# Attention layer: the probability–value product split into a high and a low pass on the tensor engine, with the low-part subtraction moved one key tile later on the vector engine

A Trainium2 kernel in raw Bass, reviewed for correctness before it was run.

## The reference

~~~python
import numpy as np
import jax
import jax.numpy as jnp
def _softmax(x, axis=-1):
    return jax.nn.softmax(x, axis=axis)
def _gelu(x):
    return jax.nn.gelu(x, approximate=True)
def _silu(x):
    return jax.nn.silu(x)
def _sigmoid(x):
    return jax.nn.sigmoid(x)
def _layernorm(x, axis=-1, eps=1e-5):
    m = jnp.mean(x, axis=axis, keepdims=True)
    v = jnp.var(x, axis=axis, keepdims=True)
    return (x - m) / jnp.sqrt(v + eps)
def _scatter_add(tgt, idx, src, axis=0):
    return tgt.at[idx].add(src)
def _segment_sum(src, seg, n):
    return jax.ops.segment_sum(src, seg, n)
kernel_name = 'mk_conv_seq_d2_conv_nchw512_101b3e'
def setup_inputs(seed: int = 0):
    np.random.seed(seed)
    _w = jnp.asarray
    def _rec_inputs():
        import jax
        import jax.numpy as jnp
        _gk = jax.random.key(seed)
        x = -0.0002928 + 1 * jax.random.normal(jax.random.fold_in(_gk, 1), (8, 512, 32, 32), jnp.float32)
        return x
    x = _rec_inputs()
    def _L0_conv_setup():
        import jax, jax.numpy as jnp
        import numpy as np
        NUM_HEADS = 8
        HEAD_DIM = 64
        GROUPS = 32
        EPS = 1e-05
        def _group_norm(x, w, b):
            B, C, H, W = x.shape
            xg = x.reshape(B, GROUPS, C // GROUPS, H, W)
            mu = xg.mean(axis=(2, 3, 4), keepdims=True)
            var = xg.var(axis=(2, 3, 4), keepdims=True)
            xn = ((xg - mu) * jax.lax.rsqrt(var + EPS)).reshape(B, C, H, W)
            return xn * w[None, :, None, None] + b[None, :, None, None]
        key = jax.random.key(seed)
        ks = jax.random.split(key, 7)
        B, C, H, W = (8, 512, 32, 32)
        x = jax.random.normal(ks[0], (B, C, H, W), dtype=jnp.float32)
        gn_w = jnp.ones((C,), dtype=jnp.float32)
        gn_b = jnp.zeros((C,), dtype=jnp.float32)
        qkv_w = jax.random.normal(ks[1], (3 * C, C), dtype=jnp.float32) * (1.0 / np.sqrt(C))
        qkv_b = jnp.zeros((3 * C,), dtype=jnp.float32)
        proj_w = jax.random.normal(ks[2], (C, C), dtype=jnp.float32) * (1.0 / np.sqrt(C))
        proj_b = jnp.zeros((C,), dtype=jnp.float32)
        return {'x': x, 'gn_w': gn_w, 'gn_b': gn_b, 'qkv_w': qkv_w, 'qkv_b': qkv_b, 'proj_w': proj_w, 'proj_b': proj_b}
    _L0_conv_all = _L0_conv_setup()
    _L0_conv_in = {k: v for k, v in _L0_conv_all.items() if k in ('gn_w', 'gn_b', 'qkv_w', 'qkv_b', 'proj_w', 'proj_b', )}
    del _L0_conv_all
    def _L1_conv_setup():
        import jax, jax.numpy as jnp
        import numpy as np
        K_TOP = 256
        LN_EPS = 1e-05
        def _layer_norm(x, w, b, eps=LN_EPS):
            m = x.mean(-1, keepdims=True)
            v = x.var(-1, keepdims=True)
            return (x - m) / jnp.sqrt(v + eps) * w + b
        key = jax.random.key(seed)
        ks = jax.random.split(key, 5)
        B, C, H, W = (16, 512, 48, 48)
        s = 1.0 / np.sqrt(C)
        x = jax.random.normal(ks[0], (B, C, H, W), jnp.float32)
        wq = jax.random.normal(ks[1], (C, C), jnp.float32) * s
        wk = jax.random.normal(ks[2], (C, C), jnp.float32) * s
        wv = jax.random.normal(ks[3], (C, C), jnp.float32) * s
        wo = jax.random.normal(ks[4], (C, C), jnp.float32) * s
        ln_w = jnp.ones((C,), jnp.float32)
        ln_b = jnp.zeros((C,), jnp.float32)
        return {'x': x, 'wq': wq, 'wk': wk, 'wv': wv, 'wo': wo, 'ln_w': ln_w, 'ln_b': ln_b}
    _L1_conv_all = _L1_conv_setup()
    _L1_conv_in = {k: v for k, v in _L1_conv_all.items() if k in ('wq', 'wk', 'wv', 'wo', 'ln_w', 'ln_b', )}
    del _L1_conv_all
    return {
        "x": x,
        "L0_conv_gn_w": _L0_conv_in["gn_w"],
        "L0_conv_gn_b": _L0_conv_in["gn_b"],
        "L0_conv_qkv_w": _L0_conv_in["qkv_w"],
        "L0_conv_qkv_b": _L0_conv_in["qkv_b"],
        "L0_conv_proj_w": _L0_conv_in["proj_w"],
        "L0_conv_proj_b": _L0_conv_in["proj_b"],
        "L1_conv_wq": _L1_conv_in["wq"],
        "L1_conv_wk": _L1_conv_in["wk"],
        "L1_conv_wv": _L1_conv_in["wv"],
        "L1_conv_wo": _L1_conv_in["wo"],
        "L1_conv_ln_w": _L1_conv_in["ln_w"],
        "L1_conv_ln_b": _L1_conv_in["ln_b"],
    }
def reference(x, L0_conv_gn_w, L0_conv_gn_b, L0_conv_qkv_w, L0_conv_qkv_b, L0_conv_proj_w, L0_conv_proj_b, L1_conv_wq, L1_conv_wk, L1_conv_wv, L1_conv_wo, L1_conv_ln_w, L1_conv_ln_b):
    import jax
    import jax.numpy as jnp
    def _L0_conv_ref(x, gn_w, gn_b, qkv_w, qkv_b, proj_w, proj_b):
        import jax, jax.numpy as jnp
        import numpy as np
        NUM_HEADS = 8
        HEAD_DIM = 64
        GROUPS = 32
        EPS = 1e-05
        def _group_norm(x, w, b):
            B, C, H, W = x.shape
            xg = x.reshape(B, GROUPS, C // GROUPS, H, W)
            mu = xg.mean(axis=(2, 3, 4), keepdims=True)
            var = xg.var(axis=(2, 3, 4), keepdims=True)
            xn = ((xg - mu) * jax.lax.rsqrt(var + EPS)).reshape(B, C, H, W)
            return xn * w[None, :, None, None] + b[None, :, None, None]
        B, C, H, W = x.shape
        N = H * W
        h = _group_norm(x, gn_w, gn_b)
        hf = h.reshape(B, C, N)
        qkv = jnp.einsum('oc,bcn->bon', qkv_w, hf) + qkv_b[None, :, None]
        qkv = qkv.reshape(B, 3, NUM_HEADS, HEAD_DIM, N)
        q, k, v = (qkv[:, 0], qkv[:, 1], qkv[:, 2])
        attn = jnp.einsum('bhdi,bhdj->bhij', q, k) * HEAD_DIM ** (-0.5)
        attn = jax.nn.softmax(attn, axis=-1)
        out = jnp.einsum('bhij,bhdj->bhdi', attn, v)
        out = out.reshape(B, C, N)
        out = jnp.einsum('oc,bcn->bon', proj_w, out) + proj_b[None, :, None]
        return x + out.reshape(B, C, H, W)
    def _L1_conv_ref(x, wq, wk, wv, wo, ln_w, ln_b):
        import jax, jax.numpy as jnp
        import numpy as np
        K_TOP = 256
        LN_EPS = 1e-05
        def _layer_norm(x, w, b, eps=LN_EPS):
            m = x.mean(-1, keepdims=True)
            v = x.var(-1, keepdims=True)
            return (x - m) / jnp.sqrt(v + eps) * w + b
        B, C, H, W = x.shape
        N = H * W
        k_actual = min(K_TOP, N)
        scale = C ** (-0.5)
        xf = x.reshape(B, C, N)
        q = jnp.einsum('oc,bcn->bon', wq, xf)
        kk = jnp.einsum('oc,bcn->bon', wk, xf)
        v = jnp.einsum('oc,bcn->bon', wv, xf)
        importance = jnp.nan_to_num(jnp.sum(xf * xf, axis=1), nan=0.0, posinf=0.0, neginf=0.0)
        _, topk_idx = jax.lax.top_k(importance, k_actual)
        idx = topk_idx[:, None, :]
        q_sel = jnp.take_along_axis(q, jnp.broadcast_to(idx, (B, C, k_actual)), axis=2).transpose(0, 2, 1)
        k_sel = jnp.take_along_axis(kk, jnp.broadcast_to(idx, (B, C, k_actual)), axis=2).transpose(0, 2, 1)
        v_sel = jnpp_take = jnp.take_along_axis(v, jnp.broadcast_to(idx, (B, C, k_actual)), axis=2).transpose(0, 2, 1)
        q_sel = _layer_norm(q_sel, ln_w, ln_b)
        k_sel = _layer_norm(k_sel, ln_w, ln_b)
        attn = jnp.einsum('bic,bjc->bij', q_sel, k_sel) * scale
        attn = jnp.nan_to_num(attn, nan=0.0, posinf=0.0, neginf=0.0)
        attn = jnp.clip(attn, -80.0, 80.0)
        attn = jax.nn.softmax(attn, axis=-1)
        attn = jnp.nan_to_num(attn, nan=0.0, posinf=0.0, neginf=0.0)
        attended = jnp.einsum('bij,bjc->bic', attn, v_sel)
        bi = jnp.arange(B)[:, None, None]
        ci = jnp.arange(C)[None, :, None]
        out = v.at[bi, ci, idx].set(attended.transpose(0, 2, 1))
        out = jnp.einsum('oc,bcn->bon', wo, out).reshape(B, C, H, W)
        return x + out
    def _gn(v, G=32, eps=1e-5):
        B_, C_, H_, W_ = v.shape
        g = v.reshape(B_, G, C_ // G, H_, W_)
        m = jnp.mean(g, axis=(2, 3, 4), keepdims=True)
        s = jnp.var(g, axis=(2, 3, 4), keepdims=True)
        return ((g - m) / jnp.sqrt(s + eps)).reshape(v.shape)
    def _ln_c(v, eps=1e-6):
        m = jnp.mean(v, axis=1, keepdims=True)
        s = jnp.var(v, axis=1, keepdims=True)
        return (v - m) / jnp.sqrt(s + eps)
    def _ln_t(v, eps=1e-5):
        m = jnp.mean(v, axis=-1, keepdims=True)
        s = jnp.var(v, axis=-1, keepdims=True)
        return (v - m) / jnp.sqrt(s + eps)
    def _to_tokens(v):
        B_, C_, H_, W_ = v.shape
        return v.reshape(B_, C_, H_ * W_).transpose(0, 2, 1)
    def _from_tokens(t, like):
        B_, C_, H_, W_ = like.shape
        return t.transpose(0, 2, 1).reshape(B_, C_, H_, W_)
    x = _L0_conv_ref(x, L0_conv_gn_w, L0_conv_gn_b, L0_conv_qkv_w, L0_conv_qkv_b, L0_conv_proj_w, L0_conv_proj_b)
    x = _L1_conv_ref(x, L1_conv_wq, L1_conv_wk, L1_conv_wv, L1_conv_wo, L1_conv_ln_w, L1_conv_ln_b)
    return x
_drawn_inputs = setup_inputs
def setup_inputs(seed=0):
    import zlib
    import numpy as np
    out = dict(_drawn_inputs(seed))
    spreads = {'L0_conv_gn_w': (1.0, 0.2),
     'L0_conv_gn_b': (0.0, 0.1),
     'L0_conv_qkv_b': (0.0, 0.1),
     'L0_conv_proj_b': (0.0, 0.1),
     'L1_conv_ln_w': (1.0, 0.6),
     'L1_conv_ln_b': (0.0, 0.8)}
    factors = {}
    for name, (base, spread) in spreads.items():
        noise = np.random.default_rng([zlib.crc32(name.encode()), seed]).standard_normal(out[name].shape)
        drawn = base * np.exp(spread * noise) if base else spread * noise
        out[name] = jnp.asarray(drawn.astype(out[name].dtype))
    for name, factor in factors.items():
        out[name] = (out[name] * factor).astype(out[name].dtype)
    return out
~~~

## The kernel before

This version passed the check below.

Parts that the change does not touch are left out, as marked.

~~~python
from contextlib import ExitStack
import numpy as np
import concourse.bass as bass
from concourse import mybir
ALU = mybir.AluOpType
ACT = mybir.ActivationFunctionType
F32 = mybir.dt.float32
F32R = mybir.dt.float32r
AX_X = mybir.AxisListType.X
P = 128
HALF = 512
BATCH, C, N = 8, 512, 1024
CT = C // P
NT = N // P
HEADS, HD = 8, 64
PAIRS = HEADS // 2
GROUP = C // 32
GN_EPS = 1e-5
ATT_SCALE = HD ** -0.5
class Plan:
    def __init__(self, start, *phases):
        self.start, self.phases = start, phases
# ... lines 23 to 28 left out
class Tally:
# ... lines 30 to 41 left out
    def after_previous(self, phase, b, key):
# ... lines 43 to 47 left out
        return self.before(phase, b) - back
    def value(self, phase, b, key, previous):
        return self.after_previous(phase, b, key) if previous else self.after(phase, b, key)
    def back(self, phase, key, k=1, same=lambda w: True):
        own = self.phases[phase]
        found = [(False, w) for w in reversed(own[:own.index(key)]) if same(w)]
# ... lines 54 to 68 left out
UNITS = dict(pro=[("v", 0), ("q", 0), ("k", 0), ("vt", 0)], first=batch_order(False, True),
# ... lines 70 to 77 left out
PIECE_SLOT = {"v": lambda n: 0, "q": lambda n: 1, "k": lambda n: 2, "o": lambda t: (t + 3) % 4}
RAW_SLOT = {"v": lambda n: 0, "q": lambda n: 1, "k": lambda n: 0, "o": lambda t: (t + 1) % 2}
def attention_layer(nc, x, w_pieces, bias_half, bias_v, bias_o, gn_wb, x1, consts):
    ident, gmat, s_const = consts
    with ExitStack() as ctx:
        def sb(name, shape, dt=F32):
            return ctx.enter_context(nc.sbuf_tensor(name, shape, dt))
        def sem(name):
            return ctx.enter_context(nc.semaphore(name))
# ... lines 87 to 107 left out
        bh = sb("bias_qk", [HD, 3 * HEADS])
        bv = sb("bias_v", [P, PAIRS])
        bo = sb("bias_o", [P, CT])
        gwb = sb("gn_weight_bias", [P, 2, CT])
        bst = sb("bn_parts", [P, 2, 6])
        mv = sb("mean_var", [P, CT, 2])
        carry = sb("carry", [P, 1])
        carry_p = sb("carry_pool", [P, 2])
        gs = sb("gn_small", [P, 8, CT])
        ring = ctx.enter_context(nc.psum_tensor("ring", [P, 2, N], F32))
        pmax = ctx.enter_context(nc.psum_tensor("pmax", [P, N], F32))
        pv = ctx.enter_context(nc.psum_tensor("pv", [P, N], F32))
        s_unit, s_max, s_rows, s_pv, s_pfree, s_gmm = (
            sem(n) for n in ("s_unit", "s_max", "s_rows", "s_pv", "s_pfree", "s_gmm"))
        s_ph, s_p32, s_qkh, s_v32, s_vh, s_mrow, s_nd, s_oh, s_hh, s_h32 = (
            sem(n) for n in ("s_ph", "s_p32", "s_qkh", "s_v32", "s_vh", "s_mrow", "s_nd", "s_oh", "s_hh", "s_h32"))
        s_pl, s_mx, s_qkl, s_vl, s_x1, s_rec, s_on, s_bn, s_mv, s_gst, s_gab, s_dset = (
            sem(n) for n in ("s_pl", "s_mx", "s_qkl", "s_vl", "s_x1", "s_rec", "s_on", "s_bn", "s_mv", "s_gst",
                             "s_gab", "s_dset"))
        s_wh, s_wl, s_ol, s_hl, s_rstd = (sem(n) for n in ("s_wh", "s_wl", "s_ol", "s_hl", "s_rstd"))
        s_raw = [sem(f"s_raw{i}") for i in range(2)]
        s_xin = [sem(f"s_xin{i}") for i in range(CT)]
        s_xout = [sem(f"s_xout{i}") for i in range(CT)]
        s_par, s_carry = sem("s_par"), sem("s_carry")
        unit = tally(lambda u: True)
        is_at = lambda u: u[0] == "at"
# ... lines 134 to 157 left out
        def _(pe):
            mm = nc.tensor.matmul
            def free(ph_, b, u):
                n = UNITS[ph_].index(u)
                prev, w = unit.back(ph_, u, 2)
                if w is not None:
                    if w[0] == "at":
                        pe.wait_ge(s_p32, at.value(ph_, b, w, prev))
                    elif w[0] == "v":
                        pe.wait_ge(s_v32, vv.value(ph_, b, w, prev))
                    elif w[0] == "vt":
                        pe.wait_ge(s_vl, vt.value(ph_, b, w, prev))
                    elif w[0] == "o":
                        pe.wait_ge(s_x1, oo.value(ph_, b, w, prev))
                    else:
                        pe.wait_ge(s_qkl, qk.value(ph_, b, w, prev))
                return ring[:, n % 2, :]
            def project(ph_, b, u, high, low, last_channels=lambda: None):
# ... lines 176 to 178 left out
                for c in range(CT):
# ... lines 180 to 182 left out
                    for i, (w, a) in enumerate(((w1, high), (w1, low), (w2, high))):
                        for n in range(2):
                            last = mm(out[:, n * HALF:(n + 1) * HALF], w, a[:, c, n * HALF:(n + 1) * HALF],
                                      start=(c == 0 and i == 0), stop=(c == CT - 1 and i == 2))
                last.then_inc(s_unit, 1)
            def turn_v(ph_, b, p):
                out = free(ph_, b, ("vt", p))
                pe.wait_ge(s_v32, vv.after(ph_, b, ("v", p)))
                for j in range(NT):
                    last = nc.tensor.transpose(out[:, j * P:(j + 1) * P], v32[:, j * P:(j + 1) * P], ident[:, :])
                last.then_inc(s_unit, 1)
            def first_pair_ready(ph_, b):
                pe.wait_ge(s_hl, tiles.after(ph_, b, CT - 1))
                pe.wait_ge(s_hh, tiles.after(ph_, b, CT - 1))
            def qk_ready(ph_, b, h):
                prev = h < 2
                pe.wait_ge(s_qkl, qk.value(ph_, b, ("k", h // 2), prev))
            def take_max(ph_, b, h, i):
                if i == 0:
# ... lines 202 to 209 left out
                for n in range(2):
                    last = mm(pmax[:, n * HALF:(n + 1) * HALF], q1[:, s, i * P:(i + 1) * P],
                              k1[:, s, n * HALF:(n + 1) * HALF], start=True, stop=True)
                last.then_inc(s_max, 1)
            def max_rows(ph_, b, h):
                pe.wait_ge(s_mx, maxes.after(ph_, b, (h, NT - 1)))
                for i in range(NT):
                    last = nc.tensor.transpose(pmax[0:1, i * P:(i + 1) * P], mcol[:, h % 2, i:i + 1], ident[:, :])
                last.then_inc(s_rows, 1)
            def scores(ph_, b, h, j):
                out = free(ph_, b, ("at", h, j))
                s = slot_of(h)
                keys = slice(j * P, (j + 1) * P)
                for n in range(2):
                    mm(out[:, n * HALF:(n + 1) * HALF], k1[:, s, keys], q1[:, s, n * HALF:(n + 1) * HALF],
                       start=True, stop=False)
                if j == 0:
                    pe.wait_ge(s_mrow, rows.after(ph_, b, h))
                for n in range(2):
                    last = mm(out[:, n * HALF:(n + 1) * HALF], k2[0:HD + 1, s, keys],
                              q2[0:HD + 1, s, n * HALF:(n + 1) * HALF], start=False, stop=True)
                last.then_inc(s_unit, 1)
            def weigh(ph_, b, h, j):
                if j == 0:
                    if h > 0:
                        pe.wait_ge(s_nd, heads.after(ph_, b, h - 1))
                    elif ph_ != "first":
                        pe.wait_ge(s_nd, heads.after_previous(ph_, b, HEADS - 1))
                    pe.wait_ge(s_vl, vt.value(ph_, b, ("vt", h // 2), h < 2))
                    pe.wait_ge(s_vh, vt.value(ph_, b, ("vt", h // 2), h < 2))
                a = h % 2
                w1 = v1[:, (h // 2) % 2, j, a:a + 2, :].rearrange("p a d -> p (a d)")
                w2 = v2[:, (h // 2) % 2, j, a:a + 2, :].rearrange("p a d -> p (a d)")
                r = j % 2
                pe.wait_ge(s_ph, at.after(ph_, b, ("at", h, j)))
                for i, (w, a_) in enumerate(((w1, ph), (w2, ph), (w1, pl))):
                    if i == 2:
                        pe.wait_ge(s_pl, at.after(ph_, b, ("at", h, j)))
                    for n in range(2):
                        last = mm(pv[:, n * HALF:(n + 1) * HALF], w, a_[:, r, n * HALF:(n + 1) * HALF],
                                  start=(j == 0 and i == 0), stop=(j == NT - 1 and i == 2))
                last.then_inc(s_pfree, 1)
            def group_sums(ph_, b, i):
                if i == 0:
                    pe.wait_ge(s_mv, tiles.after(ph_, b, CT - 1))
                    if ph_ != "pro":
                        pe.wait_ge(s_mrow, rows.after(ph_, b, HEADS - 1))
                    src = mv[:, :, 0]
                else:
                    pe.wait_ge(s_gst, gst.after(ph_, b, "esum"))
                    src = gs[:, 3, :]
                mm(pmax[:, i * 8:i * 8 + CT], gmat[:, :], src, start=True, stop=True).then_inc(s_gmm, 1)
            def attention_block(ph_, b, h, h_max, pending):
                for j in range(NT):
                    if h_max is not None:
                        take_max(ph_, b, h_max, j)
                    scores(ph_, b, h, j)
                    if j > 0:
                        weigh(ph_, b, h, j - 1)
                    elif pending is not None:
                        weigh(ph_, b, pending, NT - 1)
                    if h == HEADS - 1 and ph_ != "last" and j in (0, 2):
                        group_sums(ph_, b, j // 2)
                if h_max is not None:
                    max_rows(ph_, b, h_max)
            def pair_projections(ph_, b, p, pending):
                project(ph_, b, ("v", p), hh, hl)
                if pending is not None:
                    weigh(ph_, b, pending, NT - 1)
                project(ph_, b, ("q", p), hh, hl)
                project(ph_, b, ("k", p), hh, hl)
                turn_v(ph_, b, p)
            def output(ph_, b, t, with_max):
                def last_pair():
                    if t == 0:
                        pe.wait_ge(s_oh, pairs.after_previous(ph_, b, PAIRS - 1))
                        pe.wait_ge(s_ol, pairs.after_previous(ph_, b, PAIRS - 1))
                if t == 0:
                    pe.wait_ge(s_ol, pairs.after_previous(ph_, b, PAIRS - 2))
                if with_max:
                    take_max(ph_, b, 0, 2 * t)
# ... lines 291 to 293 left out
            def batch(ph_, b, out, nxt):
# ... lines 295 to 301 left out
                for p in range(PAIRS):
                    (ha, ma), (hb, mb) = blocks(p)
                    attention_block(ph_, b, ha, ma, ha - 1 if p else None)
                    if p + 1 < PAIRS:
                        pair_projections(ph_, b, p + 1, ha)
                        attention_block(ph_, b, hb, mb, None)
                    else:
                        attention_block(ph_, b, hb, mb, ha)
                if nxt:
                    first_pair_ready(ph_, b)
                    pair_projections(ph_, b, 0, HEADS - 1)
                else:
                    weigh(ph_, b, HEADS - 1, NT - 1)
            pe.wait_ge(s_const, 5)
            group_sums("pro", 0, 0)
            group_sums("pro", 0, 1)
            pe.wait_ge(s_dset, 5)
            first_pair_ready("pro", 0)
            pair_projections("pro", 0, 0, None)
            batch("first", 0, False, True)
            with pe.Fori(1, BATCH - 1) as b:
                batch("mid", b, True, True)
            batch("last", BATCH - 1, True, False)
            for t in range(CT):
                output("epi", 0, t, False)
        @block.scalar
        def _(act):
            def exps(ph_, b, h, j):
                n = UNITS[ph_].index(("at", h, j))
                r = j % 2
                act.wait_ge(s_unit, unit.after(ph_, b, ("at", h, j)))
                prev, w = at.back(ph_, ("at", h, j), 2)
                if w is not None:
                    act.wait_ge(s_pfree, at.value(ph_, b, w, prev))
                nc.scalar.activation(ph[:, r, :], ring[:, n % 2, :], ACT.Exp, scale=ATT_SCALE).then_inc(s_ph, 1)
                prev, w = at.back(ph_, ("at", h, j), 1)
                if w is not None:
                    act.wait_ge(s_pl, at.value(ph_, b, w, prev))
                nc.scalar.activation(p32[:, :], ring[:, n % 2, :], ACT.Exp, scale=ATT_SCALE).then_inc(s_p32, 1)
            def max_row(ph_, b, h):
                act.wait_ge(s_rows, rows.after(ph_, b, h))
                nc.scalar.mul(q2[HD:HD + 1, slot_of(h), :], pmax[0:1, :], -1.0).then_inc(s_mrow, 1)
            def qk_high(ph_, b, kind, p):
                n = UNITS[ph_].index((kind, p))
                act.wait_ge(s_unit, unit.after(ph_, b, (kind, p)))
                for a in range(2):
                    h = 2 * p + a
# ... lines 349 to 356 left out
            def v_full(ph_, b, p):
                n = UNITS[ph_].index(("v", p))
                act.wait_ge(s_unit, unit.after(ph_, b, ("v", p)))
                nc.scalar.activation(v32[:, :], ring[:, n % 2, :], ACT.Identity, bias=bv[:, p:p + 1]).then_inc(s_v32, 1)
            def v_high(ph_, b, p):
                n = UNITS[ph_].index(("vt", p))
                act.wait_ge(s_unit, unit.after(ph_, b, ("vt", p)))
                nc.scalar.activation(v1[:, p % 2, :, 0:3:2, :],
                                     ring[:, n % 2, :].rearrange("p (j a d) -> p j a d", j=NT, a=2),
                                     ACT.Copy).then_inc(s_vh, 1)
            def numer_denom(ph_, b, h):
                a = h % 2
                act.wait_ge(s_pfree, at.after(ph_, b, ("at", h, NT - 1)))
                prev, w = pairs.back(ph_, h // 2)
                if a == 0 and w is not None:
                    act.wait_ge(s_ol, pairs.value(ph_, b, w, prev))
                mine, other = slice(a * HD, (a + 1) * HD), slice((1 - a) * HD, (2 - a) * HD)
                nc.scalar.activation(num[mine, :], pv[mine, :], ACT.Copy)
                nc.scalar.activation(den[mine, :], pv[other, :], ACT.Copy).then_inc(s_nd, 1)
            def o_high(ph_, b, p):
                act.wait_ge(s_on, pairs.after(ph_, b, p))
                nc.scalar.activation(oh[:, p, :], num[:, :], ACT.Copy).then_inc(s_oh, 1)
            def normed(ph_, b, t):
                if t == 0:
                    act.wait_ge(s_gab, norm.after(ph_, b, 0))
                    if ph_ != "pro":
                        act.wait_ge(s_unit, unit.after(ph_, b, ("k", PAIRS - 1)))
                a, c = gs[:, 6, t:t + 1], gs[:, 7, t:t + 1]
                nc.scalar.activation(hh[:, t, :], xs[:, t, :], ACT.Identity, bias=c, scale=a).then_inc(s_hh, 1)
                nc.scalar.activation(xs[:, t, :], xs[:, t, :], ACT.Identity, bias=c, scale=a).then_inc(s_h32, 1)
            def attention_block(ph_, b, h, h_max, pending):
                for j in range(NT):
                    exps(ph_, b, h, j)
# ... lines 390 to 395 left out
                if h_max is not None:
                    max_row(ph_, b, h_max)
            def pair_projections(ph_, b, p, pending):
                v_full(ph_, b, p)
                if pending is not None:
# ... lines 401 to 404 left out
            def batch(ph_, b, out, nxt):
# ... lines 406 to 418 left out
                o_high(ph_, b, PAIRS - 1)
            act.wait_ge(s_par, 16 * 4)
            for t in range(CT):
                normed("pro", 0, t)
            pair_projections("pro", 0, 0, None)
            batch("first", 0, False, True)
            with act.Fori(1, BATCH - 1) as b:
                batch("mid", b, True, True)
            batch("last", BATCH - 1, True, False)
        @block.vector
        def _(dve):
            stt, tt = nc.vector.scalar_tensor_tensor, nc.vector.tensor_tensor
            def reduce_max(ph_, b, h, i):
                dve.wait_ge(s_max, maxes.after(ph_, b, (h, i)))
                nc.vector.reduce_max(mcol[:, h % 2, i:i + 1], pmax[:, :], AX_X).then_inc(s_mx, 1)
            def p_low(ph_, b, h, j):
                r = j % 2
                dve.wait_ge(s_p32, at.after(ph_, b, ("at", h, j)))
                tt(pl[:, r, :], p32[:, :], ph[:, r, :].bitcast(F32), ALU.subtract).then_inc(s_pl, 1)
            def qk_low(ph_, b, kind, p):
                n = UNITS[ph_].index((kind, p))
                dve.wait_ge(s_qkh, qk.after(ph_, b, (kind, p)))
                for a in range(2):
                    h = 2 * p + a
                    col = (HEADS if kind == "k" else 0) + h
                    to = q2[0:HD] if kind == "q" else k1[HD:P]
                    high = q1[0:HD] if kind == "q" else k1[0:HD]
                    last = stt(out=to[:, slot_of(h), :], in0=ring[a * HD:(a + 1) * HD, n % 2, :],
                               scalar=bh[:, col:col + 1], in1=high[:, slot_of(h), :].bitcast(F32),
                               op0=ALU.add, op1=ALU.subtract)
                last.then_inc(s_qkl, 1)
            def v_low(ph_, b, p):
                n = UNITS[ph_].index(("vt", p))
                dve.wait_ge(s_vh, vt.after(ph_, b, ("vt", p)))
                tt(v2[:, p % 2, :, 0:3:2, :], ring[:, n % 2, :].rearrange("p (j a d) -> p j a d", j=NT, a=2),
                   v1[:, p % 2, :, 0:3:2, :].bitcast(F32), ALU.subtract).then_inc(s_vl, 1)
            def reciprocal(ph_, b, p, part, parts):
                if part == 0:
# ... lines 457 to 464 left out
            def tile_stats(ph_, b, t):
# ... lines 466 to 469 left out
                for i in range(2):
                    nc.vector.bn_stats(bst[:, i, :], xs[:, t, i * HALF:(i + 1) * HALF]).then_inc(s_bn, 1)
                dve.wait_ge(s_bn, bn2.after(ph_, b, (t, 1)))
                nc.vector.memset(carry[:, :], 0.0)
                nc.vector.bn_aggr(mv[:, t, :], bst[:, :, :].rearrange("p a s -> p (a s)")).then_inc(s_mv, 1)
            def group_deviation(ph_, b):
                dve.wait_ge(s_gmm, gmm.after(ph_, b, 0))
                tt(gs[:, 1, :], pmax[:, 0:CT], mv[:, :, 0], ALU.subtract).then_inc(s_gst, 1)
                dve.wait_ge(s_gst, gst.after(ph_, b, "dev"))
                tt(gs[:, 2, :], gs[:, 1, :], gs[:, 1, :], ALU.mult).then_inc(s_gst, 1)
                dve.wait_ge(s_gst, gst.after(ph_, b, "sq"))
                tt(gs[:, 3, :], gs[:, 2, :], mv[:, :, 1], ALU.add).then_inc(s_gst, 1)
            def group_scale(ph_, b):
                dve.wait_ge(s_rstd, norm.after(ph_, b, 0))
                tt(gs[:, 6, :], gs[:, 5, :], gwb[:, 0, :], ALU.mult).then_inc(s_gst, 1)
                dve.wait_ge(s_gst, gst.after(ph_, b, "ws"))
                tt(gs[:, 2, :], pmax[:, 0:CT], gs[:, 6, :], ALU.mult).then_inc(s_gst, 1)
                dve.wait_ge(s_gst, gst.after(ph_, b, "bs"))
                tt(gs[:, 7, :], gwb[:, 1, :], gs[:, 2, :], ALU.subtract).then_inc(s_gab, 1)
            def attention_block(ph_, b, h, h_max):
                for j in range(NT):
                    if h_max is not None:
                        reduce_max(ph_, b, h_max, j)
                    p_low(ph_, b, h, j)
                    if h % 2 == 0 and h > 0 and 1 <= j <= 4:
                        reciprocal(ph_, b, h // 2 - 1, j - 1, 4)
                    if h % 2 == 0 and h > 0 and j == 5:
                        normalise(ph_, b, h // 2 - 1)
                    if h == HEADS - 2 and ph_ != "last" and j % 2 == 1:
                        tile_stats(ph_, b, j // 2)
                    if h == HEADS - 1 and ph_ != "last":
                        if j == 1:
                            group_deviation(ph_, b)
                        if j == 3:
                            variance_out(ph_, b)
                            group_scale(ph_, b)
            def variance_out(ph_, b):
                dve.wait_ge(s_gmm, gmm.after(ph_, b, 1))
                nc.vector.tensor_scalar(gs[:, 4, :], pmax[:, 8:8 + CT], GN_EPS, None, ALU.add).then_inc(s_gst, 1)
            def pair_projections(ph_, b, p):
# ... lines 510 to 512 left out
            def residual(ph_, b, t):
                n = UNITS[ph_].index(("o", t))
                dve.wait_ge(s_unit, unit.after(ph_, b, ("o", t)))
                dve.wait_ge(s_xin[t], xin.after(ph_, b, "r"))
                stt(out=xs[:, t, :], in0=ring[:, n % 2, :], scalar=bo[:, t:t + 1], in1=xs[:, t, :],
                    op0=ALU.add, op1=ALU.add).then_inc(s_x1, 1)
            def batch(ph_, b, out, nxt):
                if out:
                    for t in range(CT):
                        reduce_max(ph_, b, 0, 2 * t)
                        residual(ph_, b, t)
                        reduce_max(ph_, b, 0, 2 * t + 1)
                else:
                    for i in range(NT):
                        reduce_max(ph_, b, 0, i)
                for p in range(PAIRS):
                    (ha, ma), (hb, mb) = blocks(p)
                    attention_block(ph_, b, ha, ma)
                    if p + 1 < PAIRS:
                        pair_projections(ph_, b, p + 1)
                    attention_block(ph_, b, hb, mb)
                if nxt:
                    qk_low(ph_, b, "q", 0)
                for part in range(4):
                    reciprocal(ph_, b, PAIRS - 1, part, 4)
                normalise(ph_, b, PAIRS - 1)
                if nxt:
                    qk_low(ph_, b, "k", 0)
                    v_low(ph_, b, 0)
            nc.vector.memset(gs[:, 0, :], -0.5).then_inc(s_dset, 1)
            nc.vector.memset(k2[HD:HD + 1, :, :].bitcast(F32), 1.0).then_inc(s_dset, 1)
            nc.vector.memset(v1[:, :, :, 1, :].bitcast(F32), 1.0).then_inc(s_dset, 1)
            nc.vector.memset(v2[:, :, :, 1, :].bitcast(F32), 0.0).then_inc(s_dset, 1)
            nc.vector.memset(q2[HD:HD + 1, :, :].bitcast(F32), 0.0).then_inc(s_dset, 1)
            for t in range(CT):
# ... lines 548 to 560 left out
        def _(pool):
            def split_weights(ph_, b, u):
# ... lines 563 to 566 left out
                if w is not None:
                    pool.wait_ge(s_unit, unit.value(ph_, b, w, prev))
                nc.gpsimd.tensor_tensor(carry_p[:, 0:1], carry_p[:, 1:2], carry_p[:, 1:2], ALU.add)
                nc.gpsimd.tensor_scalar(wh[:, s, :], raw[:, r, :], 1.0, 0.0, ALU.mult, ALU.add).then_inc(s_wh, 1)
                pool.wait_ge(s_wh, pieces.after(ph_, b, u))
                nc.gpsimd.tensor_tensor(wl[:, s, :], raw[:, r, :], wh[:, s, :].bitcast(F32),
                                        ALU.subtract).then_inc(s_wl, 1)
            def o_low(ph_, b, p, previous=False):
                pool.wait_ge(s_oh, pairs.value(ph_, b, p, previous))
                nc.gpsimd.tensor_tensor(ol[:, p, :], num[:, :], oh[:, p, :].bitcast(F32),
                                        ALU.subtract).then_inc(s_ol, 1)
# ... lines 578 to 619 left out
        def _(sp):
            def load_piece(ph_, b, u):
                r = RAW_SLOT[u[0]](u[1])
                prev, w = raws[r].back(ph_, u)
                if w is not None:
                    sp.wait_ge(s_wl, pieces.value(ph_, b, w, prev))
                n = (["v", "q", "k", "o"].index(u[0])) * PAIRS + u[1]
                sp.dma_start(raw[:, r, :], w_pieces[n]).then_inc(s_raw[r], 16)
# ... lines 628 to 686 left out
TOP = 256
RT = TOP // P
LN_EPS = 1e-5
TOP_SCALE = C ** -0.5
CLIP = 80.0
FINITE = 3.4028234663852886e38
CHOOSE = [("t", 0), ("t", 1), ("t", 2), ("t", 3), ("e", 1), ("rows", 0), ("e", 2), ("e", 3), ("st", 0), ("st", 1),
# ... lines 694 to 700 left out
ACT_LAST = {("st", 0), ("st", 1), ("x", 0), ("e", 1), ("e", 3)}
def combine_weights(nc, raw4, parts):
    wq, wk, ww, wd, ident = parts
    with ExitStack() as ctx:
        def sb(name, shape, dt=F32):
            return ctx.enter_context(nc.sbuf_tensor(name, shape, dt))
        def sem(name):
            return ctx.enter_context(nc.semaphore(name))
# ... lines 709 to 712 left out
        acc = ctx.enter_context(nc.psum_tensor("w_acc", [P, CT, C], F32))
# ... lines 714 to 722 left out
        @block.scalar
        def _(act):
            for i in range(4):
                act.wait_ge(s_in[i], 16)
                nc.scalar.activation(split[i][:, 0, :, :], raw[:, i, :, :], ACT.Copy).then_inc(s_high, 1)
            act.wait_ge(s_prod, 1)
            nc.scalar.activation(ww[:, 0, :, :], acc[:, :, :], ACT.Copy).then_inc(s_whigh, 1)
            act.wait_ge(s_diag, CT)
            nc.scalar.activation(wd[:, 0, :, :], diag[:, :, :], ACT.Copy).then_inc(s_whigh, 1)
        @block.vector
# ... lines 733 to 755 left out
def top_layer(nc, x1, y, raw4, ln_wb, shapes_only, ident):
    with ExitStack() as ctx:
        def sb(name, shape, dt=F32):
            return ctx.enter_context(nc.sbuf_tensor(name, shape, dt))
        def sem(name):
            return ctx.enter_context(nc.semaphore(name))
# ... lines 762 to 801 left out
        ring = ctx.enter_context(nc.psum_tensor("ring1", [P, SLOTS1, N], F32))
# ... lines 803 to 813 left out
        LOWS = ("xs", "g", "qt", "kt", "at", "u")
# ... lines 815 to 831 left out
        def _(pe):
            mm, tr = nc.tensor.matmul, nc.tensor.transpose
            def free(ph_, b, u):
                prev, w = unit.back(ph_, u, 1, lambda w: ring_slot(w) == ring_slot(u))
                if w is not None:
                    if w in cp.phases["mid"]:
                        pe.wait_ge(a_cp, cp.value(ph_, b, w, prev))
                    elif w in dcp.phases["mid"]:
                        pe.wait_ge(d_cp, dcp.value(ph_, b, w, prev))
                    elif w[0] in LOWS:
                        pe.wait_ge(d_lo, hl.value(ph_, b, w, prev))
                    elif w[0] == "t":
                        pe.wait_ge(d_tl, tt_.value(ph_, b, w, prev))
                        pe.wait_ge(a_sq, sq.value(ph_, b, 2 * w[1] + 1, prev))
                    elif w[0] == "rows":
                        pe.wait_ge(d_cnt, cn.value(ph_, b, ("c", NT - 1), prev))
                    elif w[0] in "qk":
                        pe.wait_ge(d_ln, ln.value(ph_, b, (w[0], "w1"), prev))
                    else:
                        pe.wait_ge(d_sm, sf.value(ph_, b, "scale", prev))
                return ring[:, ring_slot(u), :]
            def parts(out, pairs, first=True, last=True):
# ... lines 854 to 856 left out
            def to_tokens(ph_, b, i):
# ... lines 858 to 861 left out
                for a in range(2):
                    for c in range(CT):
                        n = 2 * i + a
                        done = tr(out[:, a * C + c * P:a * C + (c + 1) * P], x1f[:, c, n * P:(n + 1) * P], ident[:, :])
                done.then_inc(s_unit, 1)
            def output(ph_, b, t):
                out = free(ph_, b, ("e", t))
# ... lines 869 to 879 left out
                for r in range(RT):
                    for a in range(2):
                        for n in range(2):
                            done = mm(out[:, n * HALF:(n + 1) * HALF], up[:, a, r, t * P:(t + 1) * P],
                                      selt[:, r, n * HALF:(n + 1) * HALF], start=False,
                                      stop=(r == RT - 1 and a == 1))
                done.then_inc(s_unit, 1)
            def spread_importance(ph_, b):
                out = free(ph_, b, ("rows", 0))
                pe.wait_ge(d_imp, im.after(ph_, b, "guard"))
                for t in range(NT):
                    done = tr(out[:, t * P:(t + 1) * P], imp[:, 1, t:t + 1].broadcast_to([P, P]), ident[:, :])
                done.then_inc(s_unit, 1)
            def turn_chosen(ph_, b, r):
                out = free(ph_, b, ("st", r))
                pe.wait_ge(d_sel, se.after(ph_, b, 0))
                for t in range(NT):
                    done = tr(out[:, t * P:(t + 1) * P], sel[:, t, r * P:(r + 1) * P].bitcast(F32), ident[:, :])
                done.then_inc(s_unit, 1)
            def gather(ph_, b):
                out = free(ph_, b, ("x", 0))
                for r in range(RT):
                    for t in range(NT):
                        for a in range(2):
                            done = mm(out[:, r * C:(r + 1) * C], sel[:, t, r * P:(r + 1) * P], work[:, a, t, :],
                                      start=(t == 0 and a == 0), stop=(t == NT - 1 and a == 1))
                done.then_inc(s_unit, 1)
            def to_channels(ph_, b, u, src, ready):
                out = free(ph_, b, u)
                ready()
                for c in range(CT):
                    for r in range(RT):
                        done = tr(out[:, c * TOP + r * P:c * TOP + (r + 1) * P], src[:, r, c * P:(c + 1) * P],
                                  ident[:, :])
                done.then_inc(s_unit, 1)
            def project(ph_, b, u, w):
                out = free(ph_, b, u)
                if u[0] == "q":
                    pe.wait_ge(d_lo, hl.after(ph_, b, ("xs", 0)))
                for r in range(RT):
                    for c in range(CT):
                        l = [xsp[:, a, c, r * P:(r + 1) * P] for a in range(2)]
                        done = parts(out[:, r * C:(r + 1) * C],
                                     ((l[0], w[:, 0, c, :]), (l[0], w[:, 1, c, :]), (l[1], w[:, 0, c, :])),
                                     c == 0, c == CT - 1)
                done.then_inc(s_unit, 1)
            def top_scores(ph_, b):
                out = free(ph_, b, ("s", 0))
                pe.wait_ge(d_lo, hl.after(ph_, b, ("kt", 0)))
                for r in range(RT):
                    for c in range(CT):
                        l = [q_t[a][:, c, r * P:(r + 1) * P] for a in range(2)]
                        for n, (q_, k_) in enumerate(((0, 0), (0, 1), (1, 0))):
                            done = mm(out[:, r * HALF:r * HALF + TOP], l[q_], k_t[k_][:, c, :],
                                      start=(c == 0 and n == 0), stop=(c == CT - 1 and n == 2))
                done.then_inc(s_unit, 1)
            def turn_weights(ph_, b):
                out = free(ph_, b, ("at", 0))
                pe.wait_ge(d_sm, sf.after(ph_, b, "less1"))
                for j in range(RT):
                    for r in range(RT):
                        done = tr(out[:, j * TOP + r * P:j * TOP + (r + 1) * P], sc[:, r, j * P:(j + 1) * P],
                                  ident[:, :])
                done.then_inc(s_unit, 1)
            def change(ph_, b):
                out = free(ph_, b, ("u", 0))
                pe.wait_ge(d_lo, hl.after(ph_, b, ("at", 0)))
                for r in range(RT):
                    for j in range(RT):
                        l = [a_t[a][:, j, r * P:(r + 1) * P] for a in range(2)]
                        g = [g_p[a][:, j, :] for a in range(2)]
                        done = parts(out[:, r * C:(r + 1) * C], ((l[0], g[0]), (l[0], g[1]), (l[1], g[0])),
                                     j == 0, j == RT - 1)
                done.then_inc(s_unit, 1)
            def phase(ph_, b):
                for u in ORDER1[ph_]:
# ... lines 956 to 984 left out
        @block.scalar
        def _(act):
            act_ = nc.scalar.activation
            def flat(ap):
# ... lines 989 to 991 left out
            def tokens(ph_, b, i):
                src = ring[:, ring_slot(("t", i)), :]
                act.wait_ge(s_unit, unit.after(ph_, b, ("t", i)))
                act_(work[:, 0, 2 * i:2 * i + 2, :].rearrange("p t c -> p (t c)"), src, ACT.Copy).then_inc(a_th, 1)
                for a in range(2):
                    prev, w = sq.back(ph_, 2 * i + a, 2)
                    if w is not None:
                        act.wait_ge(a_sq, sq.value(ph_, b, w, prev))
                    act_(junk_a[:, a, :], src[:, a * C:(a + 1) * C], ACT.Square,
                         accum_out=imp[:, 0, 2 * i + a:2 * i + a + 1]).then_inc(a_sq, 1)
            def copy(ph_, b, u):
                src = ring[:, ring_slot(u), :]
                act.wait_ge(s_unit, unit.after(ph_, b, u))
                if u[0] == "st":
                    act_(selt[:, u[1], :], src, ACT.Copy).then_inc(a_cp, 1)
                elif u[0] == "x":
                    act_(flat(xsel[:, :, :]), src, ACT.Copy).then_inc(a_cp, 1)
                else:
                    prev, w = cp.back(ph_, u, 1, lambda w: w[0] == "e")
                    if w is not None:
                        act.wait_ge(s_out[1], yout.value(ph_, b, 0 if w[1] == 1 else 1, prev))
                    act_(ys[:, 1, :], src, ACT.Copy).then_inc(a_cp, 1)
            def high(ph_, b, u):
                src = ring[:, ring_slot(u), :]
                to = high_of[u[0]]
                act.wait_ge(s_unit, unit.after(ph_, b, u))
                act_(to, src[:, 0:to.shape[1]], ACT.Copy).then_inc(a_hi, 1)
            def exps(ph_, b):
# ... lines 1020 to 1216 left out
def make_constants(nc, ctx):
    ident = ctx.enter_context(nc.sbuf_tensor("identity", [P, P], F32))
    gmat = ctx.enter_context(nc.sbuf_tensor("group_mean", [P, P], F32))
    s_const = ctx.enter_context(nc.semaphore("s_const"))
# ... lines 1221 to 1242 left out
def kernel(**inputs):
# ... lines 1244 to 1249 left out
    arrays = dict(
# ... lines 1251 to 1260 left out
        shapes=np.concatenate([np.tile(np.arange(TOP), (P, 1)), order[None, :] < order[:, None]],
# ... lines 1262 to 1264 left out
    ap = {name: nc.dram_tensor(f"in_{name}", v.shape, F32, kind="ExternalInput").ap() for name, v in arrays.items()}
    out = nc.dram_tensor("out", [BATCH, C, N], F32, kind="ExternalOutput").ap()
    x1 = nc.dram_tensor("x1", [BATCH, C, N], F32).ap()
# ... lines 1268 to 1275 left out
~~~

## The change

The author wants the tensor engine to stop waiting for the low half of each probability tile. The product with the rounded probabilities is issued as soon as they exist. The correction with the low half follows one key tile later, and the vector engine computes that half one step later, after the next row maximum. Separate semaphores release the high buffer and the low buffer, and the low buffer's also releases the finished head.

~~~diff
--- before.py
+++ after.py
@@ -116,10 +116,10 @@
         gs = sb("gn_small", [P, 8, CT])
         ring = ctx.enter_context(nc.psum_tensor("ring", [P, 2, N], F32))
         pmax = ctx.enter_context(nc.psum_tensor("pmax", [P, N], F32))
         pv = ctx.enter_context(nc.psum_tensor("pv", [P, N], F32))
-        s_unit, s_max, s_rows, s_pv, s_pfree, s_gmm = (
-            sem(n) for n in ("s_unit", "s_max", "s_rows", "s_pv", "s_pfree", "s_gmm"))
+        s_unit, s_max, s_rows, s_phu, s_plu, s_gmm = (
+            sem(n) for n in ("s_unit", "s_max", "s_rows", "s_phu", "s_plu", "s_gmm"))
         s_ph, s_p32, s_qkh, s_v32, s_vh, s_mrow, s_nd, s_oh, s_hh, s_h32 = (
             sem(n) for n in ("s_ph", "s_p32", "s_qkh", "s_v32", "s_vh", "s_mrow", "s_nd", "s_oh", "s_hh", "s_h32"))
         s_pl, s_mx, s_qkl, s_vl, s_x1, s_rec, s_on, s_bn, s_mv, s_gst, s_gab, s_dset = (
             sem(n) for n in ("s_pl", "s_mx", "s_qkl", "s_vl", "s_x1", "s_rec", "s_on", "s_bn", "s_mv", "s_gst",
@@ -228,28 +228,36 @@
                 for n in range(2):
                     last = mm(out[:, n * HALF:(n + 1) * HALF], k2[0:HD + 1, s, keys],
                               q2[0:HD + 1, s, n * HALF:(n + 1) * HALF], start=False, stop=True)
                 last.then_inc(s_unit, 1)
-            def weigh(ph_, b, h, j):
+            def weigh_high(ph_, b, h, j):
                 if j == 0:
                     if h > 0:
                         pe.wait_ge(s_nd, heads.after(ph_, b, h - 1))
                     elif ph_ != "first":
                         pe.wait_ge(s_nd, heads.after_previous(ph_, b, HEADS - 1))
                     pe.wait_ge(s_vl, vt.value(ph_, b, ("vt", h // 2), h < 2))
                     pe.wait_ge(s_vh, vt.value(ph_, b, ("vt", h // 2), h < 2))
                 a = h % 2
-                w1 = v1[:, (h // 2) % 2, j, a:a + 2, :].rearrange("p a d -> p (a d)")
-                w2 = v2[:, (h // 2) % 2, j, a:a + 2, :].rearrange("p a d -> p (a d)")
-                r = j % 2
                 pe.wait_ge(s_ph, at.after(ph_, b, ("at", h, j)))
-                for i, (w, a_) in enumerate(((w1, ph), (w2, ph), (w1, pl))):
-                    if i == 2:
-                        pe.wait_ge(s_pl, at.after(ph_, b, ("at", h, j)))
+                for i, v in enumerate((v1, v2)):
+                    w = v[:, (h // 2) % 2, j, a:a + 2, :].rearrange("p a d -> p (a d)")
                     for n in range(2):
-                        last = mm(pv[:, n * HALF:(n + 1) * HALF], w, a_[:, r, n * HALF:(n + 1) * HALF],
-                                  start=(j == 0 and i == 0), stop=(j == NT - 1 and i == 2))
-                last.then_inc(s_pfree, 1)
+                        last = mm(pv[:, n * HALF:(n + 1) * HALF], w, ph[:, j % 2, n * HALF:(n + 1) * HALF],
+                                  start=(j == 0 and i == 0), stop=False)
+                last.then_inc(s_phu, 1)
+            def weigh_low(ph_, b, h, j):
+                a = h % 2
+                w = v1[:, (h // 2) % 2, j, a:a + 2, :].rearrange("p a d -> p (a d)")
+                pe.wait_ge(s_pl, at.after(ph_, b, ("at", h, j)))
+                for n in range(2):
+                    last = mm(pv[:, n * HALF:(n + 1) * HALF], w, pl[:, j % 2, n * HALF:(n + 1) * HALF],
+                              start=False, stop=(j == NT - 1))
+                last.then_inc(s_plu, 1)
+            def finish_head(ph_, b, h):
+                weigh_high(ph_, b, h, NT - 1)
+                weigh_low(ph_, b, h, NT - 2)
+                weigh_low(ph_, b, h, NT - 1)
             def group_sums(ph_, b, i):
                 if i == 0:
                     pe.wait_ge(s_mv, tiles.after(ph_, b, CT - 1))
                     if ph_ != "pro":
@@ -264,19 +272,21 @@
                     if h_max is not None:
                         take_max(ph_, b, h_max, j)
                     scores(ph_, b, h, j)
                     if j > 0:
-                        weigh(ph_, b, h, j - 1)
+                        weigh_high(ph_, b, h, j - 1)
                     elif pending is not None:
-                        weigh(ph_, b, pending, NT - 1)
+                        finish_head(ph_, b, pending)
+                    if j > 1:
+                        weigh_low(ph_, b, h, j - 2)
                     if h == HEADS - 1 and ph_ != "last" and j in (0, 2):
                         group_sums(ph_, b, j // 2)
                 if h_max is not None:
                     max_rows(ph_, b, h_max)
             def pair_projections(ph_, b, p, pending):
                 project(ph_, b, ("v", p), hh, hl)
                 if pending is not None:
-                    weigh(ph_, b, pending, NT - 1)
+                    finish_head(ph_, b, pending)
                 project(ph_, b, ("q", p), hh, hl)
                 project(ph_, b, ("k", p), hh, hl)
                 turn_v(ph_, b, p)
             def output(ph_, b, t, with_max):
@@ -310,9 +320,9 @@
                 if nxt:
                     first_pair_ready(ph_, b)
                     pair_projections(ph_, b, 0, HEADS - 1)
                 else:
-                    weigh(ph_, b, HEADS - 1, NT - 1)
+                    finish_head(ph_, b, HEADS - 1)
             pe.wait_ge(s_const, 5)
             group_sums("pro", 0, 0)
             group_sums("pro", 0, 1)
             pe.wait_ge(s_dset, 5)
@@ -331,9 +341,9 @@
                 r = j % 2
                 act.wait_ge(s_unit, unit.after(ph_, b, ("at", h, j)))
                 prev, w = at.back(ph_, ("at", h, j), 2)
                 if w is not None:
-                    act.wait_ge(s_pfree, at.value(ph_, b, w, prev))
+                    act.wait_ge(s_phu, at.value(ph_, b, w, prev))
                 nc.scalar.activation(ph[:, r, :], ring[:, n % 2, :], ACT.Exp, scale=ATT_SCALE).then_inc(s_ph, 1)
                 prev, w = at.back(ph_, ("at", h, j), 1)
                 if w is not None:
                     act.wait_ge(s_pl, at.value(ph_, b, w, prev))
@@ -365,9 +375,9 @@
                                      ring[:, n % 2, :].rearrange("p (j a d) -> p j a d", j=NT, a=2),
                                      ACT.Copy).then_inc(s_vh, 1)
             def numer_denom(ph_, b, h):
                 a = h % 2
-                act.wait_ge(s_pfree, at.after(ph_, b, ("at", h, NT - 1)))
+                act.wait_ge(s_plu, at.after(ph_, b, ("at", h, NT - 1)))
                 prev, w = pairs.back(ph_, h // 2)
                 if a == 0 and w is not None:
                     act.wait_ge(s_ol, pairs.value(ph_, b, w, prev))
                 mine, other = slice(a * HD, (a + 1) * HD), slice((1 - a) * HD, (2 - a) * HD)
@@ -433,8 +443,11 @@
                 nc.vector.reduce_max(mcol[:, h % 2, i:i + 1], pmax[:, :], AX_X).then_inc(s_mx, 1)
             def p_low(ph_, b, h, j):
                 r = j % 2
                 dve.wait_ge(s_p32, at.after(ph_, b, ("at", h, j)))
+                prev, w = at.back(ph_, ("at", h, j), 2)
+                if w is not None:
+                    dve.wait_ge(s_plu, at.value(ph_, b, w, prev))
                 tt(pl[:, r, :], p32[:, :], ph[:, r, :].bitcast(F32), ALU.subtract).then_inc(s_pl, 1)
             def qk_low(ph_, b, kind, p):
                 n = UNITS[ph_].index((kind, p))
                 dve.wait_ge(s_qkh, qk.after(ph_, b, (kind, p)))
@@ -485,13 +498,16 @@
                 dve.wait_ge(s_gst, gst.after(ph_, b, "ws"))
                 tt(gs[:, 2, :], pmax[:, 0:CT], gs[:, 6, :], ALU.mult).then_inc(s_gst, 1)
                 dve.wait_ge(s_gst, gst.after(ph_, b, "bs"))
                 tt(gs[:, 7, :], gwb[:, 1, :], gs[:, 2, :], ALU.subtract).then_inc(s_gab, 1)
-            def attention_block(ph_, b, h, h_max):
+            def attention_block(ph_, b, h, h_max, pending):
                 for j in range(NT):
                     if h_max is not None:
                         reduce_max(ph_, b, h_max, j)
-                    p_low(ph_, b, h, j)
+                    if j > 0:
+                        p_low(ph_, b, h, j - 1)
+                    elif pending is not None:
+                        p_low(ph_, b, pending, NT - 1)
                     if h % 2 == 0 and h > 0 and 1 <= j <= 4:
                         reciprocal(ph_, b, h // 2 - 1, j - 1, 4)
                     if h % 2 == 0 and h > 0 and j == 5:
                         normalise(ph_, b, h // 2 - 1)
@@ -526,12 +542,16 @@
                     for i in range(NT):
                         reduce_max(ph_, b, 0, i)
                 for p in range(PAIRS):
                     (ha, ma), (hb, mb) = blocks(p)
-                    attention_block(ph_, b, ha, ma)
+                    attention_block(ph_, b, ha, ma, ha - 1 if p else None)
                     if p + 1 < PAIRS:
+                        p_low(ph_, b, ha, NT - 1)
                         pair_projections(ph_, b, p + 1)
-                    attention_block(ph_, b, hb, mb)
+                        attention_block(ph_, b, hb, mb, None)
+                    else:
+                        attention_block(ph_, b, hb, mb, ha)
+                p_low(ph_, b, HEADS - 1, NT - 1)
                 if nxt:
                     qk_low(ph_, b, "q", 0)
                 for part in range(4):
                     reciprocal(ph_, b, PAIRS - 1, part, 4)
~~~

## The check

The check is the build for the chip, then a run in the instruction-level simulator with its race detector on. The run must end, and the outputs must be finite and agree with the reference within bounds. The ways it can end:

A. it passes
B. a data race: two accesses to the same memory (SBUF, PSUM or DRAM) that nothing orders, a PSUM bank conflict among them
C. a semaphore race: a wait that different increments can meet, or an increment or clear that is not ordered with a wait and can change what the wait sees
D. deadlock or hang: instructions wait on each other for ever, whether the build finds the cycle, the simulator stops, or the run times out
E. NaN or inf turns up in an output or on the way
F. wrong values: finite, but they differ from the reference by more than the check allows
G. a read of memory that was never written or still holds another tile's data, or an access out of bounds
H. the build refuses the kernel: no space, an operand or instruction that the hardware rules do not allow, or a check of the builder such as low-precision accumulation
I. the chip stops the program with an error

## The review, before the run

**Riskiest: a wait cycle caused by the one-step shift.** Within a block the orders are now as follows.
- PE runs `take_max(j)`, `scores(j)`, `weigh_high(j-1)`, `weigh_low(j-2)`.
- ACT runs `exps(j)`.
- DVE runs `reduce_max(j)`, `p_low(j-1)`.

The second Exp of tile j waits for `s_pl` of j-1, which DVE now gives in iteration j rather than j-1.
- That iteration starts with `reduce_max(j)`, which needs `take_max(j)`. PE reaches it after `scores(j-1)`, `weigh_high(j-2)` and `weigh_low(j-3)`. None of these needs tile j from ACT.
- `weigh_low(j-2)` needs `p_low(j-2)` from DVE iteration j-1. That needs `s_p32` of j-2 and `s_plu` of j-4, which PE gave in its iteration j-2. No cycle.

**Other DVE work between the shifted steps.** `reciprocal` in iteration 1 waits for the previous head's `s_nd`.
- The call to `numer_denom` in ACT's block is in an omitted line.
- PE's `weigh_high(h, 0)` in iteration 1 already waits for `s_nd`, ahead of `scores(2)`. In the version that passed, the call must therefore sit after `exps(0)` or `exps(1)`.
- After `exps(1)`, ACT needs `s_pl` of tile 0. DVE gives that in iteration 1 before `reciprocal`. Both positions work. This place deserves the least trust, because a later call would now hang.
- `group_deviation` (j=1) and `variance_out` (j=3) depend on `group_sums` in PE iterations 0 and 2, which need tiles no later than these.

**Block seams.** `finish_head` issues high 7, low 6, low 7.
- With a pending head, low 7 needs `p_low(pending, NT - 1)`, which DVE issues in iteration 0 after `reduce_max(h_max, 0)`. PE issued that maximum first.
- Before pair projections, DVE issues `p_low(ph_, b, ha, NT - 1)` first, while PE runs `finish_head` after the v projection.
- At batch end, `p_low(ph_, b, HEADS - 1, NT - 1)` precedes `qk_low`, and PE finishes head 7 in both the `nxt` and the last branch.
- Each of the 64 tiles per batch gets exactly one `p_low`, one `s_phu` and one `s_plu`, all in the order of `at`. The pending argument is the same expression on PE and DVE.

**`ph`.** Its readers are `weigh_high` on PE and `p_low` on DVE.
- Overwriting slot r at tile j waits for `s_phu` of j-2.
- `s_phu` no longer implies that DVE has read the slot. ACT has already waited for `s_pl` of j-2 before the second Exp of tile j-1, earlier in its own stream. Ordered.

**`pl`.** The old `s_pfree` chain is gone. The new `dve.wait_ge(s_plu, at.value(ph_, b, w, prev))` covers the tile two back, across batches too. The first two tiles of `first` have no earlier reader.

**`p32` and ring.** Unchanged: `s_pl` one back for `p32`, and `s_p32` for the ring slot two units back.

**`pv`.** The first matmul in each of its two banks is high 0 with `start=True`. Every later matmul accumulates, and `stop` is on low 7.
- High 1 arriving before low 0 only changes the order of the sum.
- The Trainium skill's "PSUM — Partial Sum Buffer" warns against a second group clearing bits in an open bank. Here `ring` (4 banks), `pmax` (2) and `pv` (2) are disjoint.
- `numer_denom` waits for `s_plu` of tile 7, the last `pv` matmul of the head. The skill's "TensorE: Matmul & The Clock Gate" says matmuls complete in program order, so this covers the earlier ones.
- `weigh_high` at j=0 still waits for `s_nd` before restarting the banks.

**`v1`/`v2`.** `weigh_low` takes no wait of its own on `v1`, but `weigh_high` of the same head waited earlier on PE. The slot is rewritten after `turn_v` two pairs later, which follows the earlier pair's `finish_head`.

**Semaphores and build.** The two new names replace two old ones, so the count is unchanged. Each has one incrementing engine, and values reach 512. Every visible use of `s_pfree` is replaced. A use in an omitted line would break the build, but none is expected.

**Numerics.** The same three products are summed; only fp32 rounding order differs. Shapes and dtypes are as before.

Chances: A 91%, B 2%, C 1%, D 3%, E 0.5%, F 1%, G 0.5%, H 1%, I 0%.

Forecast: A

## The result

The version passed the check.

## Why

No earlier try and no run with a part left out is shown. The pass is the only run of the changed kernel, so the orders below come from the code, and each named slip is not run.

**`pl`, the buffer that lost its old cover.** Before the change, the first Exp of tile j waited for `s_pfree` of tile j-2, which came after the product with `pl`. `p_low` then waited for `s_p32` of tile j, so it inherited that order. Now the first Exp waits for `s_phu` in its place, and `s_phu` of tile j-2 does not cover the `pl` product of tile j-2. The new line `dve.wait_ge(s_plu, at.value(ph_, b, w, prev))` with `at.back(ph_, ("at", h, j), 2)` puts the order back. Without it, DVE could overwrite a slot that `weigh_low` still reads, a data race, at least where no `reduce_max` stands just ahead, as in the call before `pair_projections`. Inside a block that takes a maximum, the wait for `take_max` of the next tile, which PE issues after that `weigh_low`, also gives the order.

**`ph`, with two readers.** `s_phu` covers only the PE reader. The DVE reader, `p_low` of j-2, is covered by ACT's own order. The second Exp of j-1 waits for `s_pl` of j-2, and the first Exp of j comes after it. That cover exists because `p32` is a single buffer. With two `p32` buffers and a wait two tiles back, it would be gone.

**The accumulation in `pv`.** `weigh_high` at `j == 0`, `i == 0` sets `start` once per bank, and it precedes every low product of its head. `finish_head` issues high 7, low 6, low 7. `numer_denom` waits for `s_plu` of tile `NT - 1`, whose matmuls are the last of the head. Had it waited for `s_phu`, it could have read `pv` before the last two low products: a race, or a sum without them.

**The shifted step inside a block.** `weigh_low(ph_, b, h, j - 2)` needs `p_low` of j-2, which DVE issues in its iteration j-1. That iteration starts with `reduce_max` j-1, fed by `take_max` j-1, which PE issued one iteration before this `weigh_low`. The second Exp of j waits for `p_low` of j-1 in DVE iteration j. That iteration needs `take_max` j, which PE issues ahead of `scores` j. Nothing in it up to that `p_low` needs tile j from ACT.

**The seams.** At the end of a batch with a successor, PE runs `project` v, `finish_head`, `project` q, and DVE runs `p_low(ph_, b, HEADS - 1, NT - 1)`, then `qk_low(ph_, b, "q", 0)`. Had DVE run `qk_low` first, it would have waited through `s_qkh` for the q projection. PE would have held that behind low 7, which waits for the `p_low` standing after `qk_low`: a deadlock. The like call `p_low(ph_, b, ha, NT - 1)` stands ahead of `pair_projections` inside the batch. On both engines `pending` is `ha - 1 if p else None`, or `None` and `ha` for the second block. Each of the 64 tiles of a batch therefore gets one `p_low`, one `s_phu` and one `s_plu`, in the order of `at`.

**Numbers.** The same three products are summed; only their order in fp32 differs.

**Not settled.** Some ACT calls stand in left-out lines, those of `numer_denom` and all of `o_high` but the one for the last pair among them. The pass shows that their positions do not hang, but not where they are. The result also gives neither the margin to the bounds nor any gain in time.

## On a chip

The Trainium skill's "PSUM — Partial Sum Buffer" says that two engines in one bank and quadrant at once raise a hardware error. The code hands `pv` from PE to ACT by `s_plu` and back by `s_nd`, so no such overlap is visible there. No chip run is shown, so Exp rounding on silicon and any gain in speed remain open.

## The review in hindsight

The forecast was right. Two steps decided it. One was noting that `s_phu` "no longer implies that DVE has read the slot" and then finding the wait on `s_pl` that still orders it. The other was walking PE, ACT and DVE through the shifted iteration and each seam.

There is one real slip, in the part it trusted least: "a later call would now hang". The word "now" is wrong. The old `weigh` at `j == 0` waited for `s_nd` before `scores` of tile 2 as well, so a call after `exps` of tile 2 would have hung before the change too. The two places it lists, after `exps` of tile 0 or of tile 1, fit the printed block, whose loop opens with `exps`. The slip does not touch the conclusion.

It did not trace `o_high`, which waits for `s_on`. `normalise` stays in DVE iteration 5 and now follows `p_low` of tile 4 instead of tile 5. It therefore stands behind less work from ACT than before, and the shown lines add no cycle there.

## What to carry to other kernels

When one semaphore is split into two, list every buffer the old one released, also through a chain of waits on other engines, and find the line that now orders each. When a step moves one trip later on one engine, walk the other engines at the first trip, the last trip and every seam, because the leftover step must stand ahead of any wait on work that its consumer holds back. For a split accumulation, check that the start flag still comes first and that the reader waits for the product issued last.
